# A change to a kernel

A Trainium2 kernel in Tile for eight cores. Each change is traced through the code before it is run; then its result is given, and at the end why.

## The inputs

From the reference program:

~~~python
kernel_name = 'mk_macaron_d1_jaxref_r8_382a0a'
~~~

The reference program's inputs, by name, type and shape, before any split over the cores:

~~~text
L0_attn_x: bfloat16 [1, 1024, 256]
L0_attn_Wq: bfloat16 [256, 256]
L0_attn_Wk: bfloat16 [256, 64]
L0_attn_Wv: bfloat16 [256, 64]
L0_attn_Wo: bfloat16 [256, 256]
L0_attn_bo: bfloat16 [256]
L0_ffn_router_weight: bfloat16 [8, 256]
L0_ffn_e_score_correction_bias: bfloat16 [8]
L0_ffn_gate_w: bfloat16 [8, 176, 256]
L0_ffn_up_w: bfloat16 [8, 176, 256]
L0_ffn_down_w: bfloat16 [8, 256, 176]
L0_ffn_shared_gate_w: bfloat16 [352, 256]
L0_ffn_shared_up_w: bfloat16 [352, 256]
L0_ffn_shared_down_w: bfloat16 [256, 352]
~~~

## The kernel

This version passes the check below.

~~~python
import concourse.bass as bass
from concourse import mybir
BF = mybir.dt.bfloat16
F32 = mybir.dt.float32
ACT = mybir.ActivationFunctionType
ALU = mybir.AluOpType
AX = mybir.AxisListType
G8 = [list(range(8))]
NEG = -1.0e30
CORES = ("core_a", "core_b", "hbm")
def input_shard_spec():
    return {
        "L0_attn_x": (None, CORES, None),
        "L0_ffn_gate_w": (CORES, None, None),
        "L0_ffn_up_w": (CORES, None, None),
        "L0_ffn_down_w": (CORES, None, None),
    }
def kernel(tc, ins, outs):
    nc = tc.nc
    out = outs[0][:]
    ins = {k: v[:] for k, v in ins.items()}
    gate_w, up_w, down_w = ins["L0_ffn_gate_w"], ins["L0_ffn_up_w"], ins["L0_ffn_down_w"]
    sgw, suw, sdw = ins["L0_ffn_shared_gate_w"], ins["L0_ffn_shared_up_w"], ins["L0_ffn_shared_down_w"]
    EN = mybir.EngineType
    with (
        tc.sbuf_pool(name="const", bufs=1) as cp,
        tc.sbuf_pool(name="work", bufs=2) as wp,
        tc.psum_pool(name="psR", bufs=4) as psR,
        tc.psum_pool(name="psT", bufs=2) as psT,
        tc.psum_pool(name="psY", bufs=2) as psY,
        tc.manual_schedule(),
    ):
        gn = cp.tile([128, 256], BF, name="gn")
        un = cp.tile([128, 256], BF, name="un")
        ln_ = cp.tile([96, 256], BF, name="lnat")
        dn = cp.tile([128, 2, 176], BF, name="dn")
        x = cp.tile([128, 256], BF, name="x")
        rwn = cp.tile([8, 256], BF, name="rwn")
        biasb = cp.tile([128, 8], BF, name="biasb")
        sgn = cp.tile([128, 2, 256], BF, name="sgn")
        sun = cp.tile([128, 2, 256], BF, name="sun")
        sgl = cp.tile([128, 256], BF, name="sgl")
        sul = cp.tile([128, 256], BF, name="sul")
        sdn = cp.tile([128, 2, 384], BF, name="sdn")
        wq = cp.tile([128, 2, 256], BF, name="wq")
        wk = cp.tile([128, 2, 64], BF, name="wk")
        wv = cp.tile([128, 2, 64], BF, name="wv")
        wo = cp.tile([128, 2, 256], BF, name="wo")
        bo = cp.tile([128, 256], BF, name="bo")
        nc.scalar.dma_start(out=x[:], in_=ins["L0_attn_x"][0])
        nc.sync.dma_start(out=gn[:], in_=gate_w[0, 0:128, :])
        nc.scalar.dma_start(out=un[:], in_=up_w[0, 0:128, :])
        nc.sync.dma_start(out=rwn[:], in_=ins["L0_ffn_router_weight"])
        nc.sync.dma_start(out=dn[:], in_=down_w[0].rearrange("(p j) i -> p j i", j=2))
        nc.scalar.dma_start(out=sun[:], in_=suw[0:256, :].rearrange("(p j) h -> p j h", j=2))
        nc.sync.dma_start(out=sgn[:], in_=sgw[0:256, :].rearrange("(p j) h -> p j h", j=2))
        nc.scalar.dma_start(out=sul[0:96, :], in_=suw[256:352, :])
        nc.sync.dma_start(out=sgl[0:96, :], in_=sgw[256:352, :])
        nc.sync.dma_start(out=ln_[0:48, :], in_=gate_w[0, 128:176, :])
        nc.sync.dma_start(out=ln_[48:96, :], in_=up_w[0, 128:176, :])
        nc.sync.dma_start(out=biasb[:], in_=ins["L0_ffn_e_score_correction_bias"].partition_broadcast(128))
        nc.sync.dma_start(out=sdn[:, :, 0:352], in_=sdw.rearrange("(p j) i -> p j i", j=2))
        nc.scalar.preload_act_table_set("natural_log_exp_and_others")
        def attention_loads():
            for t in (wq, wk, wv, wo, bo):
                nc.gpsimd.memset(t[0:1, 0:1] if len(t.shape) == 2 else t[0:1, 0, 0:1], 0.0)
            nc.sync.dma_start(out=wq[:], in_=ins["L0_attn_Wq"].rearrange("(k p) m -> p k m", p=128))
            nc.sync.dma_start(out=wk[:], in_=ins["L0_attn_Wk"].rearrange("(k p) m -> p k m", p=128))
            nc.sync.dma_start(out=wv[:], in_=ins["L0_attn_Wv"].rearrange("(k p) m -> p k m", p=128))
            nc.sync.dma_start(out=wo[:], in_=ins["L0_attn_Wo"].rearrange("(k p) m -> p k m", p=128))
            nc.sync.dma_start(out=bo[:], in_=ins["L0_attn_bo"].partition_broadcast(128))
        ident = cp.tile([128, 128], BF, name="ident")
        ownG = cp.tile([128, 2, 128], BF, name="ownG")
        ownU = cp.tile([128, 2, 128], BF, name="ownU")
        ownL = cp.tile([128, 16, 2, 2, 3], BF, name="ownL")
        ownD = cp.tile([128, 256], BF, name="ownD")
        ownE = cp.tile([16, 3, 256], BF, name="ownE")
        aG = cp.tile([128, 8, 2, 128], BF, name="aG")
        aU = cp.tile([128, 8, 2, 128], BF, name="aU")
        aL = cp.tile([128, 8, 16, 2, 2, 3], BF, name="aL")
        aD = cp.tile([128, 8, 256], BF, name="aD")
        aE = cp.tile([128, 3, 256], BF, name="aE")
        eps = cp.tile([128, 1], F32, name="eps")
        c256 = cp.tile([128, 128], BF, name="c256")
        ntri = cp.tile([128, 8, 8], F32, name="ntri")
        def ptile():
            return psT.tile([128, 8, 128], BF, name="pt", tag="pt")
        wqp = cp.tile([128, 2, 4, 4, 32], BF, name="wqp")
        wkv = cp.tile([128, 2, 4, 32], BF, name="wkv")
        va = cp.tile([128, 2, 4, 17], BF, name="va")
        mkq = cp.tile([128, 2, 128], BF, name="mkq")
        core0 = cp.tile([128, 8], F32, name="core0")
        negid = cp.tile([128, 128], BF, name="negid")
        ones = cp.tile([128, 1], BF, name="ones")
        x1 = cp.tile([128, 256], F32, name="x1")
        x1b = cp.tile([128, 256], F32, name="x1b")
        weights = tc.collective(replica_groups=G8, shared_outs=[aG[:], aU[:], aL[:], aD[:], aE[:]], sems=5)
        cc1 = weights.__enter__()
        nc.vector.memset(ident[:], 1.0)
        nc.gpsimd.affine_select(out=ident[:], in_=ident[:], compare_op=ALU.is_equal, fill=0.0, base=0, pattern=[[-1, 128]], channel_multiplier=1)
        nc.vector.memset(eps[:], 1e-5)
        nc.vector.memset(c256[:], 1.0 / 256)
        nc.vector.memset(ntri[:], -1e-36)
        nc.vector.memset(sgl[96:128, :], 0.0)
        nc.vector.memset(sul[96:128, :], 0.0)
        nc.vector.memset(sdn[:, :, 352:384], 0.0)
        nc.gpsimd.affine_select(out=ntri[:], in_=ntri[:], compare_op=ALU.is_gt, fill=0.0, base=0, pattern=[[1, 8], [-1, 8]], channel_multiplier=0)
        nc.vector.memset(mkq[:], 1.0)
        nc.vector.memset(core0[:], 0.0)
        nc.vector.memset(core0[:, 0:1], 1.0)
        nc.vector.memset(ones[:], 1.0)
        nc.vector.memset(va[:], 1.0)
        nc.gpsimd.affine_select(out=mkq[:, 0, :], in_=mkq[:, 0, :], compare_op=ALU.is_gt, fill=0.0, base=0, pattern=[[-1, 128]], channel_multiplier=1)
        nc.gpsimd.affine_select(out=mkq[:, 1, :], in_=mkq[:, 1, :], compare_op=ALU.is_ge, fill=0.0, base=0, pattern=[[1, 128]], channel_multiplier=-1)
        pid = nc.vector.partition_id()
        slot = (pid + 7) % 8
        def warm(n):
            warm_ps = psT.tile([128, 512], F32, name="warm", tag="pt")
            for _ in range(n):
                nc.tensor.matmul(warm_ps[:], lhsT=ident[:], rhs=ident[:].unsqueeze(1).to_broadcast([128, 4, 128]), start=True, stop=True)
        def own_in(nat, own):
            pt = ptile()
            for k in range(2):
                nc.tensor.transpose(pt[:, k, :], nat[:, 128 * k : 128 * k + 128], ident[:])
            nc.vector.tensor_copy(own[:], pt[:, 0:2, :])
        def raw_transposed():
            px = ptile()
            for k in range(2):
                nc.tensor.transpose(px[:, k, :], x[:, 128 * k : 128 * k + 128], ident[:])
            return px
        def own_left():
            pt = ptile()
            for k in range(2):
                nc.tensor.transpose(pt[:, k, 0:96], ln_[:, 128 * k : 128 * k + 128], ident[0:96, 0:96])
            for k in range(2):
                nc.vector.tensor_copy(ownL[:, :, k, :, :], pt[:, k, 0:96].rearrange("p (m c i) -> p i m c", m=2, c=3))
        def own_down():
            pt = ptile()
            for j in range(2):
                nc.tensor.transpose(pt[:, j, :], dn[:, j, 0:128], ident[:])
            nc.scalar.copy(ownD[:].rearrange("p (j f) -> p j f", j=2), pt[:, 0:2, :])
        def own_down_left():
            pt = ptile()
            for kk in range(3):
                for j in range(2):
                    nc.tensor.transpose(pt[0:16, 2 * kk + j, :], dn[:, j, 128 + 16 * kk : 144 + 16 * kk], ident[:])
            nc.scalar.copy(ownE[:].rearrange("p k (j f) -> p (k j) f", j=2), pt[0:16, 0:6, :])
        def send_weights():
            cc, s = cc1, cc1.sems
            sends = (
                (aG[:], ownG[:], "R p k f -> S p R k f"),
                (aU[:], ownU[:], "R p k f -> S p R k f"),
                (aL[:].rearrange("p r i k m c -> p r (i k m c)"), ownL[:].rearrange("p i k m c -> p (i k m c)"), "R p f -> S p R f"),
                (aD[:], ownD[:], "R p f -> S p R f"),
                (aE[:], ownE[:], "R p k f -> S (R p) k f"),
            )
            incs = [cc.remote_dma_broadcast_einops(o, i, remote_sem=s[n], repeat=e) for n, (o, i, e) in enumerate(sends)]
            for n, t in enumerate((aG, aU, aL, aD, aE)):
                cc.wait_inc(s[n], incs[n], acquire=[t[:]])
            weights.__exit__(None, None, None)
        def masks():
            nc.vector.tensor_scalar(negid[:], ident[:], NEG, None, op0=ALU.mult)
            nc.vector.tensor_scalar(mkq[:, 1, :], mkq[:, 1, :], core0[:, bass.ds(pid, 1)], None, op0=ALU.max)
        def rstd_of(src):
            st = wp.tile([128, 6], F32, name="st")
            mv = wp.tile([128, 2], F32, name="mv")
            ln = wp.tile([128, 1], F32, name="ln")
            rs = wp.tile([128, 1], F32, name="rs")
            nc.vector.bn_stats(st[:], src)
            nc.vector.bn_aggr(mv[:], st[:])
            nc.scalar.activation(ln[:], mv[:, 1:2], ACT.Ln, bias=eps[:])
            nc.scalar.activation(rs[:], ln[:], ACT.Exp, scale=-0.5)
            return mv, rs
        def transpose2(src, dst):
            n = src.shape[1] // 128
            pt = ptile()
            for k in range(n):
                nc.tensor.transpose(pt[:, k, :], src[:, 128 * k : 128 * k + 128], ident[:])
            nc.vector.tensor_copy(dst, pt[:, 0:n, :])
        nrw = cp.tile([128, 2, 8], F32, name="nrw")
        rT = cp.tile([128, 2, 8], BF, name="rT")
        bias32 = cp.tile([128, 8], F32, name="bias32")
        ident32 = cp.tile([128, 128], F32, name="ident32")
        def router_weights():
            pt = ptile()
            for k in range(2):
                nc.tensor.transpose(pt[:, k, 0:8], rwn[:, 128 * k : 128 * k + 128], ident[0:8, 0:8])
            nc.vector.tensor_copy(rT[:], pt[:, 0:2, 0:8])
            pl = psT.tile([128, 8], F32, name="pl", tag="pt")
            for k in range(2):
                nc.tensor.matmul(pl[:], lhsT=c256[:], rhs=rT[:, k, :], start=(k == 0), stop=(k == 1))
            nc.vector.tensor_tensor(nrw[:], pl[:].unsqueeze(1).to_broadcast([128, 2, 8]), rT[:], op=ALU.subtract)
        sgT = cp.tile([128, 2, 3, 128], BF, name="sgT")
        suT = cp.tile([128, 2, 3, 128], BF, name="suT")
        sdT = cp.tile([128, 3, 256], BF, name="sdT")
        def shared_in(m):
            nat, left, T, copy = ((sgn, sgl, sgT, nc.scalar.copy), (sun, sul, suT, nc.vector.tensor_copy))[m]
            pt = ptile()
            for k in range(2):
                for j in range(2):
                    nc.tensor.transpose(pt[:, 3 * k + j, :], nat[:, j, 128 * k : 128 * k + 128], ident[:])
                nc.tensor.transpose(pt[:, 3 * k + 2, :], left[:, 128 * k : 128 * k + 128], ident[:])
            copy(T[:].rearrange("p k c f -> p (k c) f"), pt[:, 0:6, :])
        def shared_down():
            pt = ptile()
            for j in range(2):
                for c in range(2):
                    nc.tensor.transpose(pt[:, 2 * c + j, :], sdn[:, j, c : 256 : 2], ident[:])
                nc.tensor.transpose(pt[:, 4 + j, :], sdn[:, j, 256:384], ident[:])
            nc.vector.tensor_copy(sdT[:].rearrange("p c (j f) -> p (c j) f", j=2), pt[:, 0:6, :])
        def wtile(m, k, c):
            if c < 8:
                return (aG, aU)[m][:, c, k, :]
            if c < 11:
                return aL[:, :, :, k, m, c - 8].rearrange("p r i -> p (r i)")
            return (sgT, suT)[m][:, k, c - 11, :]
        def dtile(c):
            if c < 8:
                return aD[:, c, :]
            if c < 11:
                return aE[:, c - 8, :]
            return sdT[:, c - 11, :]
        def ffn(src, dst, first):
            xT32 = wp.tile([128, 2, 128], F32, name="xT32")
            xh = wp.tile([128, 256], BF, name="xh")
            xT = wp.tile([128, 2, 128], BF, name="xT")
            ex = wp.tile([128, 8], F32, name="ex")
            if first:
                own_in(gn, ownG)
                router_weights()
                mv, rs = rstd_of(src)
                p32 = raw_transposed()
                nc.vector.tensor_copy(xT32[:], p32[:, 0:2, :])
                own_in(un, ownU)
            else:
                p32 = psT.tile([128, 2, 128], F32, name="p32", tag="pt")
                for k in range(2):
                    nc.tensor.transpose(p32[:, k, :], src[:, 128 * k : 128 * k + 128], ident32[:])
                mv, rs = rstd_of(src)
                nc.scalar.copy(xT32[:], p32[:])
                warm(1)
            nc.vector.tensor_scalar(xh[:], src, mv[:, 0:1], rs[:], op0=ALU.subtract, op1=ALU.mult)
            pl = psT.tile([128, 8], F32, name="pl", tag="pt")
            for k in range(2):
                nc.tensor.matmul(pl[:], lhsT=xT32[:, k, :], rhs=nrw[:, k, :], start=(k == 0), stop=(k == 1))
            if first:
                own_down()
            nc.scalar.activation(ex[:], pl[:], ACT.Exp, scale=rs[:])
            transpose2(xh[:], xT[:])
            if first:
                own_left()
                shared_in(0)
                own_down_left()
                shared_in(1)
                nc.scalar.preload_act_table(ACT.Silu)
                send_weights()
                nc.vector.tensor_copy(bias32[:], biasb[:])
            else:
                nc.scalar.preload_act_table(ACT.Silu)
            groups = ((11, 3), (0, 4), (4, 4), (8, 3))
            pg, pu, hs = {}, {}, {}
            def project(m, gi):
                c0, n = groups[gi]
                p = psR.tile([128, 4, 128], F32, name="pp", tag="r")
                (pg, pu)[m][gi] = p
                for c in range(c0, c0 + n):
                    for k in range(2):
                        nc.tensor.matmul(p[:, c - c0, :], lhsT=wtile(m, k, c), rhs=xT[:, k, :], start=(k == 0), stop=(k == 1))
            sgs, us = {}, {}
            def silu(gi):
                c0, n = groups[gi]
                sgs[gi] = wp.tile([128, 4, 128], BF, name="sg%d" % gi)
                nc.scalar.activation(sgs[gi][:, 0:n, :], pg[gi][:, 0:n, :], ACT.Silu)
            def up_copy(gi):
                c0, n = groups[gi]
                us[gi] = wp.tile([128, 4, 128], BF, name="us%d" % gi)
                nc.scalar.copy(us[gi][:, 0:n, :], pu[gi][:, 0:n, :])
            def gated(gi):
                c0, n = groups[gi]
                hs[gi] = wp.tile([128, 4, 128], BF, name="h%d" % c0)
                nc.vector.tensor_tensor(hs[gi][:, 0:n, :], sgs[gi][:, 0:n, :], us.get(gi, pu[gi])[:, 0:n, :], op=ALU.mult)
            def weighted(gi):
                c0, n = groups[gi]
                w = cwb[:, c0 : c0 + n, :] if c0 < 8 else cwb[:, 8:9, :].to_broadcast([128, 3, 128])
                nc.vector.tensor_tensor(hs[gi][:, 0:n, :], hs[gi][:, 0:n, :], w, op=ALU.mult)
            def down(gi):
                c0, n = groups[gi]
                y, a, b = (ysr[:, 0, :], 11, 13) if gi == 0 else (ysr[:, 1, :], 0, 10)
                for c in range(c0, c0 + n):
                    nc.tensor.matmul(y, lhsT=hs[gi][:, c - c0, :], rhs=dtile(c), start=(c == a), stop=(c == b))
            order = ((0, 0), (1, 0), (0, 1), (0, 2), (1, 1), (1, 2)) if first else ((0, 0), (1, 0), (0, 1), (1, 1), (0, 2), (1, 2))
            for m, gi in order:
                project(m, gi)
            project(0, 3)
            project(1, 3)
            silu(0)
            up_copy(0)
            silu(1)
            up_copy(1)
            silu(2)
            silu(3)
            sc = wp.tile([128, 8], F32, name="sc")
            nc.vector.tensor_scalar(ex[:], ex[:], 1.0, None, op0=ALU.add)
            nc.vector.reciprocal(sc[:], ex[:])
            sf = wp.tile([128, 8], F32, name="sf")
            nc.vector.tensor_tensor(sf[:], sc[:], bias32[:], op=ALU.add)
            gs = wp.tile([128, 4], F32, name="gs")
            nc.vector.tensor_tensor(gs[:], sf[:, 0:8:2], sf[:, 1:8:2], op=ALU.add)
            def rank(v, n):
                df = wp.tile([128, n, n], F32, name="df%d" % n)
                rk = wp.tile([128, n], F32, name="rk%d" % n)
                nc.vector.tensor_tensor(df[:], v.unsqueeze(1).to_broadcast([128, n, n]), v.unsqueeze(2).to_broadcast([128, n, n]), op=ALU.subtract)
                nc.vector.tensor_tensor(df[:], df[:], ntri[:, 0:n, 0:n], op=ALU.is_gt)
                nc.vector.tensor_reduce(rk[:], df[:], axis=AX.X, op=ALU.add)
                return rk
            r4 = rank(gs[:], 4)
            ms = wp.tile([128, 8], F32, name="ms")
            nc.vector.scalar_tensor_tensor(ms[:].rearrange("p (g b) -> p g b", b=2), r4[:].unsqueeze(2).to_broadcast([128, 4, 2]), 2.0, sf[:].rearrange("p (g b) -> p g b", b=2), op0=ALU.is_lt, op1=ALU.mult)
            r8 = rank(ms[:], 8)
            wx = wp.tile([128, 8, 16], BF, name="wx")
            nc.vector.scalar_tensor_tensor(wx[:], r8[:].unsqueeze(2).to_broadcast([128, 8, 16]), 2.0, sc[:].unsqueeze(2).to_broadcast([128, 8, 16]), op0=ALU.is_lt, op1=ALU.mult)
            if first:
                shared_down()
                masks()
            gated(0)
            gated(1)
            cwb = wp.tile([128, 9, 128], BF, name="cwb")
            for c0, n in ((0, 4), (4, 4), (8, 1)):
                pc = psT.tile([128, n, 128], F32, name="pc", tag="pt")
                for c in range(c0, c0 + n):
                    l = wx[:, c, 0:1].to_broadcast([128, 128]) if c < 8 else wx[:].rearrange("p e i -> p (e i)")
                    nc.tensor.matmul(pc[:, c - c0, :], lhsT=l, rhs=ident[:], start=True, stop=True)
                nc.scalar.copy(cwb[:, c0 : c0 + n, :], pc[:])
            w0 = wp.tile([128, 8], F32, name="w0")
            ws = wp.tile([128, 1], F32, name="ws")
            wr = wp.tile([128, 1], F32, name="wr")
            ysr = psY.tile([128, 2, 256], F32, name="ysr", tag="y")
            xs = wp.tile([128, 256], F32, name="xs")
            gated(2)
            nc.vector.scalar_tensor_tensor(w0[:], r8[:], 2.0, sc[:], op0=ALU.is_lt, op1=ALU.mult)
            weighted(1)
            down(0)
            nc.vector.tensor_reduce(ws[:], w0[:], axis=AX.X, op=ALU.add)
            weighted(2)
            nc.vector.tensor_scalar(ws[:], ws[:], 1e-20, 0.8, op0=ALU.add, op1=ALU.mult)
            down(1)
            gated(3)
            nc.vector.reciprocal(wr[:], ws[:])
            weighted(3)
            down(2)
            down(3)
            v = lambda t: t.rearrange("t (j p) -> t j p", j=2)
            nc.vector.scalar_tensor_tensor(v(xs[:]), v(ysr[:, 0, :]), 0.5, src.rearrange("t (p j) -> t j p", j=2), op0=ALU.mult, op1=ALU.add)
            nc.vector.scalar_tensor_tensor(dst.rearrange("t (p j) -> t j p", j=2), v(ysr[:, 1, :]), wr[:], v(xs[:]), op0=ALU.mult, op1=ALU.add)
        def attention_constants():
            nc.gpsimd.memset(wqp[:], 0.0)
            attention_loads()
            nc.gpsimd.tensor_copy(ident32[:], ident[:])
            for k in range(2):
                nc.gpsimd.tensor_scalar(wqp[:, k, :, :, 0:16], wq[:, k, :].rearrange("p (g r d) -> p r g d", g=4, r=4), 0.25, None, op0=ALU.mult)
            nc.gpsimd.tensor_copy(wkv[:, :, :, 0:16], wk[:].rearrange("p k (g d) -> p k g d", g=4))
            nc.gpsimd.tensor_copy(wkv[:, :, :, 16:32], wv[:].rearrange("p k (g d) -> p k g d", g=4))
        ffn(x[:], x1[:], True)
        attention_constants()
        nc.scalar.preload_act_table_set("natural_log_exp_and_others")
        banks = [[]]
        def masked_bank(b, g):
            ps = psR.tile([128, 4, 128], F32, name="ps", tag="r")
            banks[b].append(ps)
            nc.tensor.matmul(ps[:].rearrange("p a f -> p (a f)"), lhsT=negid[:], rhs=mkq[:, b, :].unsqueeze(1).to_broadcast([128, 4, 128]), start=True, stop=False)
        xa = cp.tile([128, 256], BF, name="xa")
        mv, rs = rstd_of(x1[:])
        nc.vector.tensor_scalar(xa[:], x1[:], mv[:, 0:1], rs[:], op0=ALU.subtract, op1=ALU.mult)
        nc.vector.tensor_tensor(x1b[:], x1[:], bo[:], op=ALU.add)
        for g in range(4):
            masked_bank(0, g)
        warm(2)
        xaT = cp.tile([128, 2, 128], BF, name="xaT")
        transpose2(xa[:], xaT[:])
        kv = cp.tile([128, 128], BF, name="kv")
        kvo = cp.tile([128, 128], BF, name="kvo")
        every = cp.tile([128, 8, 128], BF, name="every")
        pk = psT.tile([128, 128], F32, name="pk", tag="pt")
        for k in range(2):
            nc.tensor.matmul(pk[:], lhsT=wkv[:, k, :, :].rearrange("p g d -> p (g d)"), rhs=xaT[:, k, :], start=(k == 0), stop=(k == 1))
        nc.vector.tensor_copy(kvo[:], pk[:])
        with tc.collective(replica_groups=G8, shared_outs=[every[:]], sems=1) as cc:
            (recv,) = cc.sems
            inc = cc.remote_dma_broadcast_einops(every[:], kvo[:], remote_sem=recv, repeat="R p f -> S p R f")
            cc.wait_inc(recv, inc, acquire=[every[:]])
        pq = psT.tile([128, 4, 128], F32, name="pq", tag="pt")
        qT = cp.tile([128, 4, 128], BF, name="qT")
        for r in range(4):
            for k in range(2):
                nc.tensor.matmul(pq[:, r, :], lhsT=wqp[:, k, r, :, :].rearrange("p g d -> p (g d)"), rhs=xaT[:, k, :], start=(k == 0), stop=(k == 1))
        nc.scalar.copy(qT[:, 0:2, :], pq[:, 0:2, :])
        nc.vector.tensor_copy(qT[:, 2:4, :], pq[:, 2:4, :])
        warm(2)
        po = [psY.tile([128, 8, 17], F32, name="po", tag="y") for _ in range(2)]
        pT = cp.tile([128, 2, 4, 4, 128], BF, name="pT")
        def score(b, g):
            o = 32 * g
            nc.tensor.matmul(banks[b][g][:].rearrange("p a f -> p (a f)"), lhsT=(kvo, kv)[b][o : o + 32, :], rhs=qT[o : o + 32, :, :].rearrange("p r f -> p (r f)"), start=False, stop=True, tile_position=(o, 0))
        def weight(b, g):
            nc.scalar.activation(pT[:, b, g, :, :], banks[b][g][:], ACT.Exp)
        def value_rows(b):
            pt = ptile()
            nc.tensor.transpose(pt[:, 0, :], (kvo, kv)[b][:], ident[:])
            nc.vector.tensor_copy(va[:, b, :, 0:16], pt[:, 0, :].rearrange("p (g d) -> p g d", g=4)[:, :, 16:32])
        def values(b, g):
            for r in range(4):
                nc.tensor.matmul(po[g // 2][:, 4 * (g % 2) + r, :], lhsT=pT[:, b, g, r, :], rhs=va[:, b, g, :], start=(b + g % 2 + r == 0), stop=(b + g % 2 + r == 5))
        for g in range(4):
            score(0, g)
        for g in range(4):
            weight(0, g)
        value_rows(0)
        warm(3)
        nc.vector.tensor_copy(kv[:], every[:, bass.ds(slot, 1), :].rearrange("p a f -> p (a f)"))
        banks.append([])
        for g in range(4):
            masked_bank(1, g)
            score(1, g)
            weight(1, g)
        value_rows(1)
        for g in range(4):
            values(0, g)
        rden = cp.tile([128, 16], F32, name="rden")
        at = cp.tile([128, 256], BF, name="at")
        atT = cp.tile([128, 2, 128], BF, name="atT")
        x2 = cp.tile([128, 256], F32, name="x2")
        def normalise(po, hf):
            a = slice(8 * hf, 8 * hf + 8)
            nc.vector.reciprocal(rden[:, a], po[:, :, 16])
            nc.vector.tensor_tensor(at[:, 128 * hf : 128 * hf + 128].rearrange("p (h d) -> p h d", h=8), po[:, :, 0:16], rden[:, a].unsqueeze(2).to_broadcast([128, 8, 16]), op=ALU.mult)
        def project_out(pw, hf):
            pt = ptile()
            nc.tensor.transpose(pt[:, 0, :], at[:, 128 * hf : 128 * hf + 128], ident[:])
            nc.vector.tensor_copy(atT[:, hf, :], pt[:, 0, :])
            nc.tensor.matmul(pw[:], lhsT=atT[:, hf, :], rhs=wo[:, hf, :], start=(hf == 0), stop=(hf == 1))
        rng = cp.tile([128, 16], F32, name="rng")
        far = cp.tile([128, 1], F32, name="far")
        safe = cp.tile([128, 1], BF, name="safe")
        cnt = cp.tile([1, 1], mybir.dt.int32, name="cnt")
        pw = psT.tile([128, 256], F32, name="pw", tag="pt")
        values(1, 0)
        values(1, 1)
        normalise(po[0], 0)
        nc.vector.tensor_tensor(rng[:, 0:8], rden[:, 0:8], po[0][:, :, 16], op=ALU.max)
        warm(1)
        values(1, 2)
        project_out(pw, 0)
        values(1, 3)
        normalise(po[1], 1)
        nc.vector.tensor_tensor(rng[:, 8:16], rden[:, 8:16], po[1][:, :, 16], op=ALU.max)
        nc.vector.tensor_reduce(far[:], rng[:], axis=AX.X, op=ALU.max)
        warm(2)
        pt = ptile()
        nc.tensor.transpose(pt[:, 0, :], at[:, 128:256], ident[:])
        nc.vector.tensor_scalar(safe[:], far[:], 1e25, None, op0=ALU.is_lt)
        nc.vector.tensor_copy(atT[:, 1, :], pt[:, 0, :])
        pc = psT.tile([1, 1], F32, name="pc", tag="pt")
        nc.tensor.matmul(pc[:], lhsT=safe[:], rhs=ones[:], start=True, stop=True)
        nc.tensor.matmul(pw[:], lhsT=atT[:, 1, :], rhs=wo[:, 1, :], start=False, stop=True)
        nc.scalar.copy(cnt[:], pc[:])
        nc.vector.tensor_tensor(x2[:], pw[:], x1b[:], op=ALU.add)
        warm(1)
        nsafe = nc.values_load(cnt[0:1, 0:1], min_val=0, max_val=128, skip_runtime_bounds_check_because="a count of 128 partitions")
        with tc.If(nsafe != 128, preferred_fallthrough_block=False):
            pf = psY.tile([128, 16, 17], F32, name="pf", tag="y")
            for hp in range(8):
                g, r0 = hp // 2, 2 * (hp % 2)
                o = 32 * g
                ps = psR.tile([128, 2, 2, 128], F32, name="pf2", tag="r")
                for b in range(2):
                    nc.tensor.matmul(ps[:, :, b, :], lhsT=mkq[:, b, :], rhs=negid[:].unsqueeze(1).to_broadcast([128, 2, 128]), start=(b == 0), stop=False)
                for b in range(2):
                    ks = (kvo, kv)[b][o : o + 32, :]
                    for a in range(2):
                        nc.tensor.matmul(ps[:, a, b, :], lhsT=qT[o : o + 32, r0 + a, :], rhs=ks, start=False, stop=(a + b == 2), tile_position=(o, 0))
                nm = wp.tile([128, 2], F32, name="nm")
                nc.vector.tensor_reduce(nm[:], ps[:].rearrange("p a b f -> p a (b f)"), axis=AX.X, op=ALU.max)
                nc.vector.tensor_scalar(nm[:], nm[:], -1.0, None, op0=ALU.mult)
                pe = wp.tile([128, 2, 2, 128], BF, name="pe")
                for a in range(2):
                    nc.scalar.activation(pe[:, a, :, :], ps[:, a, :, :], ACT.Exp, bias=nm[:, a : a + 1])
                pt = ptile()
                for a in range(2):
                    for b in range(2):
                        nc.tensor.transpose(pt[:, 2 * a + b, :], pe[:, a, b, :], ident[:])
                pet = wp.tile([128, 4, 128], BF, name="pet")
                nc.vector.tensor_copy(pet[:], pt[:, 0:4, :])
                for a in range(2):
                    for b in range(2):
                        nc.tensor.matmul(pf[:, 4 * g + r0 + a, :], lhsT=pet[:, 2 * a + b, :], rhs=va[:, b, g, :], start=(b == 0), stop=(b == 1))
            pw = psT.tile([128, 256], F32, name="pw2", tag="pt")
            for hf in range(2):
                normalise(pf[:, 8 * hf : 8 * hf + 8, :], hf)
                project_out(pw, hf)
            nc.vector.tensor_tensor(x2[:], pw[:], x1b[:], op=ALU.add)
        x3 = cp.tile([128, 256], BF, name="x3")
        ffn(x2[:], x3[:], False)
        allx = cp.tile([128, 8, 256], BF, name="allx")
        with tc.collective(replica_groups=G8, shared_outs=[allx[:]], sems=2) as cc:
            for i in range(2):
                a = slice(64 * i, 64 * i + 64)
                inc = cc.remote_dma_broadcast_einops(allx[a], x3[a, :], remote_sem=cc.sems[i], repeat="R p f -> S p R f")
                cc.wait_inc(cc.sems[i], inc, acquire=[allx[a]])
        o = out[0].rearrange("(r p) f -> p r f", p=128)
        nc.sync.dma_start(out=o[0:64], in_=allx[0:64])
        nc.scalar.dma_start(out=o[64:128], in_=allx[64:128])
~~~

## The check

Each version is built for the chip and then run in the instruction-level simulator with its race detector on. The run must end, and the outputs must be finite and agree with the reference within bounds. A version can fail by a data race, a semaphore race, a deadlock, NaN or inf, wrong values, a read of memory that it has not written, or a refusal by the build. The simulator fills memory that was never written with NaN and refuses most reads of bytes that still belong to an earlier tile. Tile gives a tile its slot at its first write; tiles of one tag take their slots in the order in which the code first writes them, while other ready work may be reordered; a deadlock over slots is found when the kernel is built.

## Change 1, to the kernel above

~~~diff
--- before.py
+++ after.py
@@ -83,8 +83,8 @@
         eps = cp.tile([128, 1], F32, name="eps")
         c256 = cp.tile([128, 128], BF, name="c256")
         ntri = cp.tile([128, 8, 8], F32, name="ntri")
-        def ptile():
-            return psT.tile([128, 8, 128], BF, name="pt", tag="pt")
+        def ptile(y=False):
+            return (psY if y else psT).tile([128, 8, 128], BF, name="pt", tag="y" if y else "pt")
         wqp = cp.tile([128, 2, 4, 4, 32], BF, name="wqp")
         wkv = cp.tile([128, 2, 4, 32], BF, name="wkv")
         va = cp.tile([128, 2, 4, 17], BF, name="va")
@@ -114,17 +114,17 @@
         nc.gpsimd.affine_select(out=mkq[:, 1, :], in_=mkq[:, 1, :], compare_op=ALU.is_ge, fill=0.0, base=0, pattern=[[1, 128]], channel_multiplier=-1)
         pid = nc.vector.partition_id()
         slot = (pid + 7) % 8
-        def warm(n):
-            warm_ps = psT.tile([128, 512], F32, name="warm", tag="pt")
+        def warm(n, cols=512, pool=None):
+            warm_ps = (pool or psT).tile([128, cols], F32, name="warm", tag="r" if pool is psR else "pt")
             for _ in range(n):
-                nc.tensor.matmul(warm_ps[:], lhsT=ident[:], rhs=ident[:].unsqueeze(1).to_broadcast([128, 4, 128]), start=True, stop=True)
+                nc.tensor.matmul(warm_ps[:], lhsT=ident[:], rhs=ident[:].unsqueeze(1).to_broadcast([128, cols // 128, 128]), start=True, stop=True)
         def own_in(nat, own):
             pt = ptile()
             for k in range(2):
                 nc.tensor.transpose(pt[:, k, :], nat[:, 128 * k : 128 * k + 128], ident[:])
             nc.vector.tensor_copy(own[:], pt[:, 0:2, :])
         def raw_transposed():
-            px = ptile()
+            px = ptile(True)
             for k in range(2):
                 nc.tensor.transpose(px[:, k, :], x[:, 128 * k : 128 * k + 128], ident[:])
             return px
@@ -140,7 +140,7 @@
                 nc.tensor.transpose(pt[:, j, :], dn[:, j, 0:128], ident[:])
             nc.scalar.copy(ownD[:].rearrange("p (j f) -> p j f", j=2), pt[:, 0:2, :])
         def own_down_left():
-            pt = ptile()
+            pt = ptile(True)
             for kk in range(3):
                 for j in range(2):
                     nc.tensor.transpose(pt[0:16, 2 * kk + j, :], dn[:, j, 128 + 16 * kk : 144 + 16 * kk], ident[:])
@@ -200,7 +200,7 @@
                 for j in range(2):
                     nc.tensor.transpose(pt[:, 3 * k + j, :], nat[:, j, 128 * k : 128 * k + 128], ident[:])
                 nc.tensor.transpose(pt[:, 3 * k + 2, :], left[:, 128 * k : 128 * k + 128], ident[:])
-            copy(T[:].rearrange("p k c f -> p (k c) f"), pt[:, 0:6, :])
+            return lambda: copy(T[:].rearrange("p k c f -> p (k c) f"), pt[:, 0:6, :])
         def shared_down():
             pt = ptile()
             for j in range(2):
@@ -225,38 +225,8 @@
             xh = wp.tile([128, 256], BF, name="xh")
             xT = wp.tile([128, 2, 128], BF, name="xT")
             ex = wp.tile([128, 8], F32, name="ex")
-            if first:
-                own_in(gn, ownG)
-                router_weights()
-                mv, rs = rstd_of(src)
-                p32 = raw_transposed()
-                nc.vector.tensor_copy(xT32[:], p32[:, 0:2, :])
-                own_in(un, ownU)
-            else:
-                p32 = psT.tile([128, 2, 128], F32, name="p32", tag="pt")
-                for k in range(2):
-                    nc.tensor.transpose(p32[:, k, :], src[:, 128 * k : 128 * k + 128], ident32[:])
-                mv, rs = rstd_of(src)
-                nc.scalar.copy(xT32[:], p32[:])
-                warm(1)
-            nc.vector.tensor_scalar(xh[:], src, mv[:, 0:1], rs[:], op0=ALU.subtract, op1=ALU.mult)
-            pl = psT.tile([128, 8], F32, name="pl", tag="pt")
-            for k in range(2):
-                nc.tensor.matmul(pl[:], lhsT=xT32[:, k, :], rhs=nrw[:, k, :], start=(k == 0), stop=(k == 1))
-            if first:
-                own_down()
-            nc.scalar.activation(ex[:], pl[:], ACT.Exp, scale=rs[:])
-            transpose2(xh[:], xT[:])
-            if first:
-                own_left()
-                shared_in(0)
-                own_down_left()
-                shared_in(1)
-                nc.scalar.preload_act_table(ACT.Silu)
-                send_weights()
-                nc.vector.tensor_copy(bias32[:], biasb[:])
-            else:
-                nc.scalar.preload_act_table(ACT.Silu)
+            def stats():
+                return rstd_of(src)
             groups = ((11, 3), (0, 4), (4, 4), (8, 3))
             pg, pu, hs = {}, {}, {}
             def project(m, gi):
@@ -288,24 +258,19 @@
                 y, a, b = (ysr[:, 0, :], 11, 13) if gi == 0 else (ysr[:, 1, :], 0, 10)
                 for c in range(c0, c0 + n):
                     nc.tensor.matmul(y, lhsT=hs[gi][:, c - c0, :], rhs=dtile(c), start=(c == a), stop=(c == b))
-            order = ((0, 0), (1, 0), (0, 1), (0, 2), (1, 1), (1, 2)) if first else ((0, 0), (1, 0), (0, 1), (1, 1), (0, 2), (1, 2))
-            for m, gi in order:
-                project(m, gi)
-            project(0, 3)
-            project(1, 3)
-            silu(0)
-            up_copy(0)
-            silu(1)
-            up_copy(1)
-            silu(2)
-            silu(3)
-            sc = wp.tile([128, 8], F32, name="sc")
-            nc.vector.tensor_scalar(ex[:], ex[:], 1.0, None, op0=ALU.add)
-            nc.vector.reciprocal(sc[:], ex[:])
-            sf = wp.tile([128, 8], F32, name="sf")
-            nc.vector.tensor_tensor(sf[:], sc[:], bias32[:], op=ALU.add)
-            gs = wp.tile([128, 4], F32, name="gs")
-            nc.vector.tensor_tensor(gs[:], sf[:, 0:8:2], sf[:, 1:8:2], op=ALU.add)
+            w0 = wp.tile([128, 8], F32, name="w0")
+            ws = wp.tile([128, 1], F32, name="ws")
+            wr = wp.tile([128, 1], F32, name="wr")
+            xs = wp.tile([128, 256], F32, name="xs")
+            cwb = wp.tile([128, 9, 128], BF, name="cwb")
+            def normalised():
+                nc.vector.tensor_scalar(xh[:], src, mv[:, 0:1], rs[:], op0=ALU.subtract, op1=ALU.mult)
+            def logits():
+                pl = psT.tile([128, 8], F32, name="pl", tag="pt")
+                for k in range(2):
+                    nc.tensor.matmul(pl[:], lhsT=xT32[:, k, :], rhs=nrw[:, k, :], start=(k == 0), stop=(k == 1))
+                nc.scalar.activation(ex[:], pl[:], ACT.Exp, scale=rs[:])
+                nc.scalar.preload_act_table(ACT.Silu)
             def rank(v, n):
                 df = wp.tile([128, n, n], F32, name="df%d" % n)
                 rk = wp.tile([128, n], F32, name="rk%d" % n)
@@ -313,43 +278,139 @@
                 nc.vector.tensor_tensor(df[:], df[:], ntri[:, 0:n, 0:n], op=ALU.is_gt)
                 nc.vector.tensor_reduce(rk[:], df[:], axis=AX.X, op=ALU.add)
                 return rk
-            r4 = rank(gs[:], 4)
-            ms = wp.tile([128, 8], F32, name="ms")
-            nc.vector.scalar_tensor_tensor(ms[:].rearrange("p (g b) -> p g b", b=2), r4[:].unsqueeze(2).to_broadcast([128, 4, 2]), 2.0, sf[:].rearrange("p (g b) -> p g b", b=2), op0=ALU.is_lt, op1=ALU.mult)
-            r8 = rank(ms[:], 8)
-            wx = wp.tile([128, 8, 16], BF, name="wx")
-            nc.vector.scalar_tensor_tensor(wx[:], r8[:].unsqueeze(2).to_broadcast([128, 8, 16]), 2.0, sc[:].unsqueeze(2).to_broadcast([128, 8, 16]), op0=ALU.is_lt, op1=ALU.mult)
+            r = {}
+            def route_groups():
+                sc = wp.tile([128, 8], F32, name="sc")
+                nc.vector.tensor_scalar(ex[:], ex[:], 1.0, None, op0=ALU.add)
+                nc.vector.reciprocal(sc[:], ex[:])
+                sf = wp.tile([128, 8], F32, name="sf")
+                nc.vector.tensor_tensor(sf[:], sc[:], bias32[:], op=ALU.add)
+                gs = wp.tile([128, 4], F32, name="gs")
+                nc.vector.tensor_tensor(gs[:], sf[:, 0:8:2], sf[:, 1:8:2], op=ALU.add)
+                r4 = rank(gs[:], 4)
+                ms = wp.tile([128, 8], F32, name="ms")
+                nc.vector.scalar_tensor_tensor(ms[:].rearrange("p (g b) -> p g b", b=2), r4[:].unsqueeze(2).to_broadcast([128, 4, 2]), 2.0, sf[:].rearrange("p (g b) -> p g b", b=2), op0=ALU.is_lt, op1=ALU.mult)
+                r.update(sc=sc, ms=ms)
+            def route_experts():
+                sc, ms = r["sc"], r["ms"]
+                r8 = rank(ms[:], 8)
+                wx = wp.tile([128, 8, 16], BF, name="wx")
+                nc.vector.scalar_tensor_tensor(wx[:], r8[:].unsqueeze(2).to_broadcast([128, 8, 16]), 2.0, sc[:].unsqueeze(2).to_broadcast([128, 8, 16]), op0=ALU.is_lt, op1=ALU.mult)
+                r.update(r8=r8, wx=wx)
+            def expert_weights(parts):
+                wx = r["wx"]
+                for c0, n in parts:
+                    pc = psT.tile([128, n, 128], F32, name="pc", tag="pt")
+                    for c in range(c0, c0 + n):
+                        l = wx[:, c, 0:1].to_broadcast([128, 128]) if c < 8 else wx[:].rearrange("p e i -> p (e i)")
+                        nc.tensor.matmul(pc[:, c - c0, :], lhsT=l, rhs=ident[:], start=True, stop=True)
+                    nc.scalar.copy(cwb[:, c0 : c0 + n, :], pc[:])
+            def weight_sum(i):
+                if i == 0:
+                    nc.vector.scalar_tensor_tensor(w0[:], r["r8"][:], 2.0, r["sc"][:], op0=ALU.is_lt, op1=ALU.mult)
+                elif i == 1:
+                    nc.vector.tensor_reduce(ws[:], w0[:], axis=AX.X, op=ALU.add)
+                elif i == 2:
+                    nc.vector.tensor_scalar(ws[:], ws[:], 1e-20, 0.8, op0=ALU.add, op1=ALU.mult)
+                else:
+                    nc.vector.reciprocal(wr[:], ws[:])
+            v = lambda t: t.rearrange("t (j p) -> t j p", j=2)
             if first:
+                warm(6, 128, psR)
+                own_in(gn, ownG)
+                router_weights()
+                p32 = raw_transposed()
+                mv, rs = stats()
+                nc.vector.tensor_copy(xT32[:], p32[:, 0:2, :])
+                warm(3, 128, psR)
+                own_in(un, ownU)
+                warm(3, 128, psR)
+                own_down()
+                normalised()
+                logits()
+                transpose2(xh[:], xT[:])
+                project(0, 1)
+                project(0, 2)
+                silu(1)
+                silu(2)
+                nc.vector.tensor_copy(bias32[:], biasb[:])
+                route_groups()
+                own_left()
+                copy_gate = shared_in(0)
+                copy_gate()
+                own_down_left()
+                project(0, 0)
+                silu(0)
+                copy_up = shared_in(1)
+                copy_up()
+                send_weights()
+                project(1, 1)
+                project(1, 0)
+                project(1, 2)
+                route_experts()
                 shared_down()
+                expert_weights(((0, 4), (4, 4)))
+                project(0, 3)
+                project(1, 3)
+                silu(3)
+                expert_weights(((8, 1),))
+                ysr = psY.tile([128, 2, 256], F32, name="ysr", tag="y")
+                gated(1)
+                gated(0)
+                gated(2)
+                weight_sum(0)
+                weighted(1)
+                weight_sum(1)
+                weighted(2)
+                weight_sum(2)
+                down(0)
+                gated(3)
+                weight_sum(3)
+                weighted(3)
                 masks()
-            gated(0)
-            gated(1)
-            cwb = wp.tile([128, 9, 128], BF, name="cwb")
-            for c0, n in ((0, 4), (4, 4), (8, 1)):
-                pc = psT.tile([128, n, 128], F32, name="pc", tag="pt")
-                for c in range(c0, c0 + n):
-                    l = wx[:, c, 0:1].to_broadcast([128, 128]) if c < 8 else wx[:].rearrange("p e i -> p (e i)")
-                    nc.tensor.matmul(pc[:, c - c0, :], lhsT=l, rhs=ident[:], start=True, stop=True)
-                nc.scalar.copy(cwb[:, c0 : c0 + n, :], pc[:])
-            w0 = wp.tile([128, 8], F32, name="w0")
-            ws = wp.tile([128, 1], F32, name="ws")
-            wr = wp.tile([128, 1], F32, name="wr")
-            ysr = psY.tile([128, 2, 256], F32, name="ysr", tag="y")
-            xs = wp.tile([128, 256], F32, name="xs")
-            gated(2)
-            nc.vector.scalar_tensor_tensor(w0[:], r8[:], 2.0, sc[:], op0=ALU.is_lt, op1=ALU.mult)
-            weighted(1)
-            down(0)
-            nc.vector.tensor_reduce(ws[:], w0[:], axis=AX.X, op=ALU.add)
-            weighted(2)
-            nc.vector.tensor_scalar(ws[:], ws[:], 1e-20, 0.8, op0=ALU.add, op1=ALU.mult)
-            down(1)
-            gated(3)
-            nc.vector.reciprocal(wr[:], ws[:])
-            weighted(3)
-            down(2)
-            down(3)
-            v = lambda t: t.rearrange("t (j p) -> t j p", j=2)
+                down(1)
+                down(2)
+                down(3)
+            else:
+                p32 = psT.tile([128, 2, 128], F32, name="p32", tag="pt")
+                for k in range(2):
+                    nc.tensor.transpose(p32[:, k, :], src[:, 128 * k : 128 * k + 128], ident32[:])
+                mv, rs = stats()
+                nc.scalar.copy(xT32[:], p32[:])
+                warm(2)
+                normalised()
+                logits()
+                transpose2(xh[:], xT[:])
+                for gi in (0, 1, 2):
+                    project(0, gi)
+                    project(1, gi)
+                project(0, 3)
+                project(1, 3)
+                silu(0)
+                up_copy(0)
+                silu(1)
+                up_copy(1)
+                silu(2)
+                silu(3)
+                route_groups()
+                route_experts()
+                expert_weights(((0, 4), (4, 4), (8, 1)))
+                gated(0)
+                gated(1)
+                gated(2)
+                weight_sum(0)
+                weighted(1)
+                weight_sum(1)
+                ysr = psY.tile([128, 2, 256], F32, name="ysr", tag="y")
+                down(0)
+                gated(3)
+                weight_sum(2)
+                weighted(2)
+                weight_sum(3)
+                weighted(3)
+                down(1)
+                down(2)
+                down(3)
             nc.vector.scalar_tensor_tensor(v(xs[:]), v(ysr[:, 0, :]), 0.5, src.rearrange("t (p j) -> t j p", j=2), op0=ALU.mult, op1=ALU.add)
             nc.vector.scalar_tensor_tensor(dst.rearrange("t (p j) -> t j p", j=2), v(ysr[:, 1, :]), wr[:], v(xs[:]), op0=ALU.mult, op1=ALU.add)
         def attention_constants():
@@ -418,10 +479,14 @@
         warm(3)
         nc.vector.tensor_copy(kv[:], every[:, bass.ds(slot, 1), :].rearrange("p a f -> p (a f)"))
         banks.append([])
-        for g in range(4):
+        for g in (0, 2):
             masked_bank(1, g)
+            masked_bank(1, g + 1)
             score(1, g)
+            score(1, g + 1)
             weight(1, g)
+            weight(1, g + 1)
+            warm(1)
         value_rows(1)
         for g in range(4):
             values(0, g)
~~~

### Trace

1. The diff, hunk by hunk.
   - `ptile` may take its bank from psY, tag "y".
   - `warm` takes a column count and may use psR, tag "r".
   - `raw_transposed` and `own_down_left` move to tag "y".
   - `shared_in` returns its copy as a lambda.
   - The top of `ffn` is cut. Its statements become `stats`, `normalised`, `logits`, `route_groups`, `route_experts`, `expert_weights` and `weight_sum`.
   - The tiles w0, ws, wr, xs and cwb are created earlier.
   - The `if first` branch gets a new order of projects, silus, routing and `send_weights()`.
   - The `else` branch is re-laid with similar content.
   - In attention, the second block of masked banks runs in pairs, with a `warm(1)` after each pair.

2. Tag "y", two slots. In code order the first writes are raw_transposed, own_down_left, ysr (first ffn), the two po tiles, pf, and ysr again. px is read by one vector copy into xT32. own_down_left's bank is read by `nc.scalar.copy(ownE...)`. ysr comes third and takes px's slot, whose reader is long past on the vector queue. A tile of [128, 8, 128] bf16 is 2048 bytes, exactly one bank. There is no cycle here.

3. Shapes of `warm`. With cols=128 the tile is [128, 128] F32 and rhs is [128, 1, 128], so 128 columns match. With the default, 512 // 128 = 4, as before. The tag is "r" only when `pool is psR`. `ident` is made by the memset and the affine_select ahead of it. This closes.

4. Tag "r", four slots, in the first ffn: are they enough? The tiles are three warms (W1 to W3), then (0,1), (0,2), (0,0), (1,1), (1,0), (1,2), (0,3), (1,3). W1 to W3 take slots 0 to 2 and have no readers. (0,1) takes 3, (0,2) takes 0, (0,0) takes 1 and (1,1) takes 2. (1,0) needs silu(1) and (1,2) needs silu(2), both earlier on the scalar queue. (0,3) needs silu(0), also earlier. (1,3) needs gated(1) to free (1,1), or silu(3) to free (0,3). On the vector queue gated(1) follows the route_experts operations and the sdT copy, none of which waits on project(1,3). gated(1) itself needs sgs[1] and pu[1], both already produced. No cycle appears.

5. Tag "pt", two slots. `shared_in(0)` is followed at once by `copy_gate()`, and `shared_in(1)` by `copy_up()`, so each bank has its reader next. `expert_weights` allocates pc tiles, each read by a scalar copy queued right behind. The scalar queue at that point holds silu(0), the suT/sgT and ownE copies, then the cwb copies, and all their inputs come from earlier PE work. This closes.

6. Closures. `normalised` and `logits` use mv and rs of `ffn`, assigned before the calls in both branches. ysr is assigned before `down`. cwb rows 0 to 7 are written before weighted(1) and weighted(2), row 8 before weighted(3). `r["wx"]` is set in route_experts before the first expert_weights. These close.

7. What do the moved projects read? The new first branch runs
   `transpose2(xh[:], xT[:])`, `project(0, 1)`, `project(0, 2)`, `silu(1)`, `silu(2)`, and only later `send_weights()`.
   groups[1] is (0, 4) and groups[2] is (4, 4). For m=0 and c=0, `wtile` returns `(aG, aU)[m][:, c, k, :]`, which is aG[:, 0, 0, :]. A middle trip, c=3 with k=1, reads aG[:, 3, 1, :]. The last, in group 2, is c=7, k=1, reading aG[:, 7, 1, :]. So all eight slots of aG are read by 16 matmuls.

8. Who writes aG? The only writer is `cc.remote_dma_broadcast_einops(o, i, remote_sem=s[n], ...)` inside `send_weights`, with n=0. The only permission to read is `cc.wait_inc(s[n], incs[n], acquire=[t[:]])`, also inside `send_weights`. No memset or other copy touches aG. The collective's `__enter__` lists aG in `shared_outs`, but moves no data. In the old order send_weights stood before every project with c below 11; in the new order the 16 aG matmuls stand before it.

9. Could the read still be ordered after the arrival by something else? Dependencies are tracked in the order in which the code makes accesses, so a read traced before the send and the acquire gets no edge from them. At best a later write is made to wait on this read. The PE reaches project(0,1) after xT, which depends on x, rstd and the transpose; none of these waits on s[0]. Own-side, ownG is copied early, so the aG broadcast could be issued early if nothing held it, but a peer's arrival is still not waited for. The Trainium skill's DMA page says the ordering available is the completion semaphore, with data landed only at the full increment. No such wait precedes these matmuls on the PE.

10. Which symptom comes first? If the sends are held behind the reads on each core, likely nothing has landed when project(0,1) runs, and aG holds bytes that nobody wrote. If they are not held, peers' writes race with the reads. The read of never-written bytes fails at the matmul itself, before silu or any output could show NaN. The race is the alternative label.

11. Remaining places. project(0,0) reads sgT, with `copy_gate()` before it; project(1,0) reads suT after `copy_up()`. project(1,1), (1,2) and both group 3 projects follow send_weights. In `down`, group 0 starts at c=11 in ysr[:, 0] and finishes before group 1's start at c=0 clears the shared bank's bits; as the skill's PSUM page puts it, a start clears bits but not data, so the finished half stands. The attention pairs write four distinct banks, each start=True before its score. The else branch runs with all aG, aU, aL, aD and aE acquired already. These are sound.

12. Weighing. Space, slots and accumulation close. The fault of steps 7 to 9 holds on every core: aG is consumed ahead of its only writer and its only wait. The forecast is a read of memory not yet written; a race on the same bytes is second, and a build refusal of a read before a first write third.

Verdict before the run: it reads memory that it has not written, or goes out of bounds (chance of passing: 4 in 100).

### Result

The version read memory that it had not written, or went out of bounds.

~~~text
concourse.bass_interp.WorkerFailure: Worker process crashed during simulation: 1 (exit code 1), 2 (exit code 1), 3 (exit code 1), 4 (exit code 1), 5 (exit code 1), 6 (exit code 1), 7 (exit code 1), 8 (exit code 1)
Worker 1 raised RuntimeError: Attempt to read data for sbuf tensor aG_148 (id: 29) accessed memory that's uninitialized
(The other workers' errors are in this exception's `raised`, and on stderr.)
~~~

## Trying a fix

Steps 7 to 9 found it. The message's SBUF tensor aG_148 is the tile aG. On worker 1, the likely reader is project(0, 1), the first reader traced ahead of send_weights(). Moving both early projects and their silus below that call supplies the acquire.

~~~diff
--- before.py
+++ after.py
@@ -330,8 +330,4 @@
                 logits()
                 transpose2(xh[:], xT[:])
-                project(0, 1)
-                project(0, 2)
-                silu(1)
-                silu(2)
                 nc.vector.tensor_copy(bias32[:], biasb[:])
                 route_groups()
@@ -345,4 +341,8 @@
                 copy_up()
                 send_weights()
+                project(0, 1)
+                project(0, 2)
+                silu(1)
+                silu(2)
                 project(1, 1)
                 project(1, 0)
~~~

Every read of the five gathered tiles now follows its acquire. Tag "r" sees three warms, then (0,0), (0,1), (0,2), (1,1). The tile (1,0) needs silu(0), (1,2) needs silu(1) and (0,3) needs silu(2); (1,3) needs silu(3) or gated(1). None of these waits on the tile it frees a slot for. A hidden second fault in the rewritten branch or the attention pairs is the remaining risk. Chance of passing: 88 in 100.

The patched version passed the check.

The run confirms that the moved reads of `aG` now wait for the arrival, and that neither slots nor a hidden fault stops the simulated program; it was not run on a chip. The patch cures the fault. It gives up placing the two early gate projections and their silus ahead of `route_groups()` and of the shared gate and up transposes. Another place to mend is a split `send_weights`, with the broadcast and acquire of `aG` soon after `own_in(gn, ownG)`.

## Why change 1 failed

The rule that decides the case comes from how the tools define `cc.wait_inc`: by default it executes nothing itself and, of this core's accesses of the acquired buffer, binds only those that come later in the code. Before the change, `send_weights()` stood ahead of every project. Change 1 put `project(0, 1)` and `project(0, 2)` ahead of it, so nothing made their reads of `aG` wait for the count. A chip would be harmed too: the matmuls would take whatever bytes `aG` held.

The trace in hindsight. The forecast was right, by the real cause. Steps 7 to 9 decided it and hold.

Step 2 stands when recounted: px, own_down_left's tile and ysr are first, second and third on two slots. Step 4's eleven "r" tiles also recount correctly, as three warms and eight projects.

Step 5 is false in one detail: it puts the suT copy on the scalar queue, but `shared_in(1)` copies with `nc.vector.tensor_copy`; the sgT and ownE copies are scalar. Its conclusion that tag "pt" closes is unaffected, since `copy_up()` still follows its transposes at once.

The result settles step 10's doubt: the unwritten read was reported, and no race. Step 12's build refusal did not occur, since the message comes from simulation. The patched version passed with the tag "y" moves and the attention pairs of the change as they were, and with only the order of the tag "r" tiles altered, so the check found no second fault there.

To carry over. When projections are moved ahead of a collective's send to overlap work, check for each gathered buffer they read that its broadcast and its `wait_inc` with `acquire=` stand earlier in the code.
